# A change to a kernel

A Trainium2 kernel in raw Bass. Each change is traced through the code before it is run; then its result is given, and at the end why.

## The inputs

From the reference program:

~~~python
kernel_name = 'mk_gps_d2_gnn_r16_e6b60b'
~~~

The reference program's inputs, by name, type and shape:

~~~text
x: float32 [6250, 256]
src: int32 [100000]
dst: int32 [100000]
edge_attr_10: float32 [100000, 10]
edge_attr_4: float32 [100000, 4]
L0_gnn_W1: float32 [256, 1024]
L0_gnn_b1: float32 [1024]
L0_gnn_gamma: float32 [1024]
L0_gnn_beta: float32 [1024]
L0_gnn_W2: float32 [1024, 256]
L0_gnn_b2: float32 [256]
L0_mix_w_norm1: float32 [256]
L0_mix_w_qkv: float32 [256, 768]
L0_mix_w_out: float32 [256, 256]
L0_mix_b_out: float32 [256]
L0_mix_w_norm2: float32 [256]
L0_ffn_router_w1: float32 [256, 128]
L0_ffn_router_b1: float32 [128]
L0_ffn_router_w2: float32 [128, 6]
L0_ffn_router_b2: float32 [6]
L0_ffn_expert_w1: float32 [6, 256, 256]
L0_ffn_expert_b1: float32 [6, 256]
L0_ffn_expert_w2: float32 [6, 256, 256]
L0_ffn_expert_b2: float32 [6, 256]
L0_ffn_expert_w3: float32 [6, 256, 256]
L0_ffn_expert_b3: float32 [6, 256]
L1_gnn_w_00_0: float32 [64, 64]
L1_gnn_w_11_0: float32 [64, 64]
L1_gnn_w_01_1: float32 [64, 64]
L1_gnn_w_10_1: float32 [64, 64]
L1_gnn_fc_w1: float32 [10, 64]
L1_gnn_fc_w2: float32 [64, 1]
L1_mix_Wqkv: float32 [1536, 256]
L1_mix_Wout: float32 [256, 512]
L1_mix_bout: float32 [256]
L1_ffn_Wr: float32 [256, 8]
L1_ffn_br: float32 [8]
L1_ffn_W1: float32 [8, 256, 512]
L1_ffn_b1: float32 [8, 512]
L1_ffn_W2: float32 [8, 512, 256]
L1_ffn_b2: float32 [8, 256]
L1_ffn_gamma: float32 [256]
L1_ffn_beta: float32 [256]
~~~

## The kernel

This version passes the check below. Parts that the changes do not touch are left out, as marked.

~~~python
import math
from contextlib import ExitStack
import concourse.bass as bass
from concourse import mybir
F32 = mybir.dt.float32
I32 = mybir.dt.int32
U32 = mybir.dt.uint32
ALU = mybir.AluOpType
ACT = mybir.ActivationFunctionType
AX = mybir.AxisListType.X
ds = bass.ds
N, D, E = 6250, 256, 100000
P = 128
TN = 125
BN = 2 * TN
NB = N // BN
DC = D // P
WIN = 48
# ... lines 19 to 21 left out
NG = NTILE // 2
# ... lines 23 to 29 left out
NE0, RH0 = 6, 128
# ... lines 31 to 35 left out
JOB = 2 * P
CAP = 26 * JOB
NJ = (2 * N + NE0 * (JOB - 1)) // JOB
RW = 258
NPADS = NE0 + NJ - -(-2 * N // JOB)
ORDER5 = [NB - 2, NB - 1, *range(NB - 2)]
BATCHES = [*((b, b + 2) for b in range(0, NB - 7, 2)), *((b, b + 1) for b in range(NB - 7, NB))]
RING = 12
# ... lines 44 to 48 left out
class Steps:
    def __init__(self, sem, *names):
        self.sem, self.names, self.at = sem, names, 0
    def done(self, ins, name):
        assert self.names[self.at % len(self.names)] == name, (self.names, self.at, name)
        self.at += 1
        ins.then_inc(self.sem, 1)
    def wait(self, eng, i, name):
        value = i * len(self.names) + self.names.index(name) + 1
        if not isinstance(value, int) or value > 0:
            eng.wait_ge(self.sem, value)
# ... lines 60 to 62 left out
    def start(self, ins, u):
        ins.then_inc(self.sems[u], 16)
    def start_rows(self, e, dst, src, u):
        for part in (slice(0, CUT), slice(CUT, TN)):
            e.dma_start(dst[part], src[part]).then_inc(self.sems[u], 16)
    def wait(self, eng, u, h):
        value = 16 * self.per * (h + 1)
        if not isinstance(value, int) or value > 0:
            eng.wait_ge(self.sems[u], value)
def pipeline(eng, n, stages, unroll=2, loop=True):
    deepest = max(lag for _, lag in stages)
    steps = n + deepest
    first = deepest + unroll
    def one(s, k=None):
        for fn, lag in stages:
            i = s - lag
            if k is not None:
                fn(k * unroll + i, i % unroll, k + i // unroll)
            elif 0 <= i < n:
                fn(i, i % unroll, i // unroll)
    turns = max(0, (n - first) // unroll)
    if turns < 2 or not loop:
        first, turns = steps, 0
    for s in range(min(first, steps)):
        one(s)
    if turns:
        with eng.Fori(0, turns) as k:
            for u in range(unroll):
                one(first + u, k)
    for s in range(first + turns * unroll, steps):
        one(s)
def gps_kernel(nc, A, out):
    top = ExitStack()
    sem_names = iter(range(10000))
    def sem(name):
        return top.enter_context(nc.semaphore(f"{name}_{next(sem_names)}"))
# ... lines 99 to 101 left out
    class Phase:
# ... lines 103 to 110 left out
        def sb(self, name, shape, dt=F32):
            return self.ctx.enter_context(nc.sbuf_tensor(f"{self.name}_{name}", shape, dt))
        def sem(self, name):
            self.sems.append(nc.alloc_semaphore(name=f"{self.name}_{name}"))
            return self.sems[-1]
        def steps(self, name, *names):
            return Steps(self.sem(name), *names)
        def landing(self, name, slots, per=1):
            return Landing([self.sem(f"{name}{u}") for u in range(slots)], per)
    def sb(name, shape, dt=F32):
        return top.enter_context(nc.sbuf_tensor(name, shape, dt))
    def scratch(name, shape, dt=F32):
        return nc.dram_tensor(name, shape, dt).ap()
    def rows_of(dram, i):
        return dram[ds(i * BN, BN), :].rearrange("(t p) f -> p t f", t=2)
# ... lines 126 to 129 left out
    with top:
        ps = top.enter_context(nc.psum_tensor("ps", [P, 8, 512], F32))
        ident = sb("ident", [P, P])
        ones = sb("ones", [P, P])
        iota = sb("iota", [P, P])
# ... lines 135 to 148 left out
        s_w2 = sem("gin_w2")
# ... lines 150 to 152 left out
        hid = layer0.enter_context(nc.sbuf_tensor("gin_hid", [P, 2, HC, BN], F32))
        tables = top.enter_context(ExitStack())
# ... lines 155 to 165 stand in the diff
        x3_d = scratch("x3_d", (N, D))
        f3T_d = scratch("f3T_d", (2 * NB, P, DC * TN))
        f3_d = scratch("f3_d", (N, D))
        rel_d = scratch("rel_d", (P, NTILE))
        left_d = scratch("left_d", (P, NTILE))
        base_d = scratch("base_d", (1, NG), I32)
        emb_d = scratch("emb_d", (NTILE * P, 10))
        mix1_d = scratch("mix1_d", (P, DC * D))
        s_const = sem("const")
        s_tables = sem("tables")
        s_held = {engine: sem(f"held_{engine}") for engine in ("DVE", "PE", "Pool")}
        with nc.Block() as block:
            @block.gpsimd
            def _(e):
# ... lines 180 to 185 left out
                e.affine_select(out=ident[:, :], in_=ident[:, :], compare_op=ALU.not_equal, fill=1.0, base=0,
                                pattern=[[-1, P]], channel_multiplier=1).then_inc(s_const, 1)
# ... lines 188 to 199 left out
        def every(first, period, n):
            return [first + period * i for i in range(n)]
        def tile_of(dram, i):
            return dram[ds(i * TN, TN), :]
        def reach(edge, side):
# ... lines 205 to 211 stand in the diff
        CLOSES = [max(k for k in range(NTILE) if MEETS[k][0] <= b <= MEETS[k][1]) for b in range(NT)]
        WINS = [min(WIN, 4 * math.ceil((2 * SPAN * min((2 * g + 2) * P / E, 1.0) + 3) / 4)) for g in range(NG)]
# ... lines 214 to 220 left out
        with Phase("p0") as ph:
# ... lines 222 to 228 left out
            base = ph.sb("base", [P, NG])
# ... lines 230 to 237 left out
            mv = ph.sb("mv", [TN, NT, 2])
            pre = ph.sb("pre", [TN, 2, NT])
            rs = ph.sb("rs", [TN, 2, NT])
            shift = ph.sb("shift", [TN, NT])
            s_in, s_f, s_t, s_c, s_b, s_x, s_g, s_tab, s_fill = (ph.sem(n) for n in
# ... lines 243 to 246 left out
            xn_out = ph.sem("xn_out")
            pres = ph.steps("pres", "pre")
            root = ph.steps("root", "r0", "r1")
            shifted = ph.steps("shifted", "shift")
            normed = ph.steps("normed", *(str(t) for t in range(LT)))
            with nc.Block() as block:
                @block.sync
                def _(e):
# ... lines 255 to 258 left out
                    for k, name in enumerate(("src", "dst")):
                        e.dma_start(raw_i[0:full, k, :], A[name][0:full * RU].rearrange("(r u) -> r u", u=RU)).then_inc(s_in, 16)
# ... lines 261 to 287 left out
                def _(e):
                    e.memset(raw_i[full:RR, 0, :], 0).then_inc(s_fill, 1)
                    e.wait_ge(s_fill, 1)
                    e.memset(raw_i[full:RR, 1, :], -1).then_inc(s_fill, 1)
# ... lines 292 to 309 left out
                def _(e):
                    for b in range(NB // LB):
                        shifted.wait(e, b, "shift")
# ... lines 313 to 318 left out
                        for part in (slice(0, CUT), slice(CUT, TN)):
                            e.dma_start(spread(xn_d[0:N, :])[part, at, :], xn[part, at, :]).then_inc(xn_out, 16)
                    e.wait_ge(xn_out, 32 * (NB // LB))
                @block.vector
                def _(e):
                    box = [0]
                    s_v = ph.sem("v")
                    def step(ins):
                        chained(e, ins, s_v, box)
                    def row_stats(b):
                        x_in.wait(e, b, 0)
                        for k in range(LT * b, LT * (b + 1)):
                            ins = e.bn_stats(st[:, k, :], xin[:, k, :])
                        step(ins)
                        for k in range(2 * LB * b, 2 * LB * (b + 1)):
                            ins = e.bn_aggr(mv[:, k, :], st[:, k, :])
                        step(ins)
                        at = slice(2 * LB * b, 2 * LB * (b + 1))
                        step(e.tensor_scalar(pre[:, 0, at], mv[:, at, 1], 1.0, LN_EPS, ALU.mult, ALU.add))
                        pres.done(e.tensor_scalar(pre[:, 1, at], mv[:, at, 1], 1.0 + 1e-6, 1e-6 * LN_EPS,
                                                  ALU.mult, ALU.add), "pre")
# ... lines 340 to 350 left out
                    e.wait_ge(s_in, 2 * 16 * (1 + RR - full))
# ... lines 352 to 379 left out
                    first = lo_t[:, :].rearrange("p (g j) -> p g j", j=2)[:, :, 0]
# ... lines 381 to 404 left out
        with Phase("p3f") as ph:
# ... lines 406 to 412 left out
            s_rows, s_hot, s_sum, s_add = (ph.sem(n) for n in ("rows", "hot", "sum", "add"))
            s_idx, s_pe, s_dve, s_chain, s_own, s_end = (ph.sem(n) for n in ("idx", "go_pe", "go_dve", "chain", "own", "end"))
            with nc.Block() as block:
                @block.sync
                def _(e):
                    some = e.value_load(flag0[0:1, 0:1], min_val=0, max_val=E)
                    with e.If(some > 0):
                        e.wait_ge(s_tables, 3 * 16)
                        e.dma_start(lft[:, :], left_d).then_inc(s_own, 16)
                        e.dma_start(rows[:, :, :], xn_d[0:N, :].rearrange("(t p) f -> p t f", p=TN)).then_inc(s_own, 16)
# ... lines 423 to 491 left out
        def one_hot(e, to, offsets, w=WIN):
# ... lines 493 to 511 left out
        with Phase("g1") as ph:
# ... lines 513 to 516 left out
            ring = ph.sb("ring", [P, DC, RING1 + WIN])
# ... lines 518 to 523 left out
            spare = hT[:, :, :, :].rearrange("p u c n -> p (u c n)")
# ... lines 525 to 541 left out
            v1 = ph.sb("v1", [TN, 2, DC, P + HD0])
# ... lines 543 to 553 left out
            mix = ph.sb("mix", [P, DC, D])
# ... lines 555 to 606 left out
            mixed = ph.steps("mixed", "d0", "s0", "d1", "s1", "T", "mix")
# ... lines 608 to 629 left out
            scaled = ph.steps("scaled", "wr")
# ... lines 631 to 655 left out
            with nc.Block() as block:
# ... lines 657 to 733 left out
                            e.sem_inc(s_held["Pool"], 1)
# ... lines 735 to 813 left out
                def _(e):
# ... lines 815 to 843 left out
                        def step(ins):
                            chained(e, ins, s_split, turns)
# ... lines 846 to 891 left out
                        joined.done(e.tensor_tensor(to, to, ps[:, 2, 0:DC * HEAVY].rearrange("p (c n) -> p c n", c=DC), ALU.add), "add")
# ... lines 893 to 916 left out
                            folded.done(e.tensor_tensor(to, to, ring[:, :, RING1:RING1 + WIN], ALU.add), "pad")
# ... lines 918 to 938 left out
                        accd.done(e.tensor_tensor(kv_acc[:, :], kv_acc[:, :], ps[:, 3, 0:DC * (P + HD0)], ALU.add), "acc")
# ... lines 940 to 954 left out
                        mixed.done(e.tensor_copy(kvT[:, :, :], ps[:, 3, 0:DC * P].rearrange("p (c n) -> p c n", c=DC)), "T")
                    def mix_copy(i):
                        e.wait_ge(s_m, 2)
                        mixed.done(e.tensor_copy(mix[:, :, :], ps[:, 3, :].rearrange("p (c n) -> p c n", c=DC)), "mix")
# ... lines 959 to 1029 left out
                    def step(ins):
                        chained(e, ins, s_v, box)
                    box[0] = HC
                    e.wait_ge(s_v, HC)
                    b1, gamma, beta = (vecs[:, k, :] for k in range(3))
# ... lines 1035 to 1042 left out
                def _(e):
                    def count(g):
# ... lines 1045 to 1061 left out
                    def sums(g):
# ... lines 1063 to 1066 left out
                        if g // 2 in AFTER and bank_of(g // 2) == 2:
                            scaled.wait(e, 0, "wr")
# ... lines 1069 to 1078 left out
                    def turn_x(i):
                        xrs.wait(e, i, "t1")
                        xcopy.wait(e, i - 1, "T")
# ... lines 1082 to 1088 left out
                    def project_kv(t):
                        def stage(i):
                            xcopy.wait(e, i, "T")
# ... lines 1092 to 1106 left out
                    def outer_kv(i):
                        feat.wait(e, i, "k")
                        acts.wait(e, i, "v1")
                        accd.wait(e, i - 1, "acc")
# ... lines 1111 to 1118 left out
                    def mix_turn(i):
                        mixed.wait(e, 0, "s1")
# ... lines 1121 to 1123 left out
                    def mix_out(i):
                        mixed.wait(e, 0, "T")
# ... lines 1126 to 1128 left out
                    def denominators(i):
                        a_in.wait(e, i % AR, i // AR)
                        hsum.wait(e, i - 1, "h")
                        if i == 0:
                            mixed.wait(e, 0, "mix")
# ... lines 1134 to 1143 left out
                    def turn_weights(i):
                        if i == 0:
                            e.wait_ge(s_attr, 16 * (1 + RR - full))
                            joined.wait(e, NB - 1, "add")
                        rcopy.wait(e, i - 1, "T")
# ... lines 1149 to 1152 left out
                    def turn_emb(i):
                        if i == 0:
                            e.wait_ge(e_in, 16 * len(chunk_rows(0)))
                            rcopy.wait(e, ST - 1, "T")
                        ecopy.wait(e, i - 1, "embT")
                        eturn.done(e.transpose(ps[0:UU * K1, 2, 0:P], emb[:, i * UU * K1:(i + 1) * UU * K1], ident[:, :]), "turn")
                    def hidden_of(i):
                        if i == 0:
                            e.wait_ge(s_wb, 16 * UU)
                            acts.wait(e, NB - 1, "v1")
# ... lines 1163 to 1170 left out
                    def turn_h(i):
                        own_in.wait(e, i % SR, i // SR)
                        formed.wait(e, i - 1, "h")
                        if i == 0:
                            xcopy.wait(e, NB - 1, "T")
# ... lines 1176 to 1218 left out
        class RowNorm:
# ... lines 1220 to 1230 left out
            def row_stats(self, e, i, u, x):
                self.norm.wait(e, i - self.bufs, self.last)
                for t in range(self.tiles):
                    self.stats.done(e.bn_stats(self.st[:, u, t, :], x[:, t, :]), f"stats{t}")
                self.stats.wait(e, i, f"stats{self.tiles - 1}")
                e.sem_inc(s_held["DVE"], 1)
                for t in range(self.tiles):
                    self.stats.done(e.bn_aggr(self.mv[:, u, t, :], self.st[:, u, t, :]), f"aggr{t}")
                self.stats.wait(e, i, f"aggr{self.tiles - 1}")
                self.stats.done(e.tensor_scalar(self.pre[:, u, :], self.mv[:, u, :, 1], 1.0, LN_EPS,
                                                ALU.mult, ALU.add), "pre")
# ... lines 1242 to 1245 left out
            def scaled(self, e, u, t, dst, src):
                return e.tensor_scalar(dst, src, self.mv[:, u, t, 0:1], self.rs[:, u, t:t + 1],
                                       ALU.subtract, ALU.mult)
# ... lines 1249 to 1252 left out
        store1 = layer0.enter_context(nc.sbuf_tensor("store1", [TN, 2 * NB * D], F32))
        x1s = store1[:, :].rearrange("p (t f) -> p t f", t=2 * NB)
        s_w6 = sem("w6")
# ... lines 1256 to 1268 left out
        gates = layer0.enter_context(nc.sbuf_tensor("gates", [TN, NT, 2], F32))
        job_row = layer0.enter_context(nc.sbuf_tensor("job_row", [P, NJ], I32))
        job_expert = layer0.enter_context(nc.sbuf_tensor("job_expert", [P, NJ], I32))
        job_rank = layer0.enter_context(nc.sbuf_tensor("job_rank", [P, NJ], F32))
        with Phase("p5") as ph:
# ... lines 1274 to 1280 stand in the diff
            rw2 = ph.sb("rw2", [P, NE0])
            rb2 = ph.sb("rb2", [TN, NE0])
            rh = ph.sb("rh", [P, 2, BN])
            before = ph.sb("before", [TN, TN])
# ... lines 1285 to 1294 left out
            meta = ph.sb("meta", [TN, NT, 2])
            second = ph.sb("second", [TN, NT])
            picks = ph.sb("picks", [TN, 2, NT, NE0])
            chosen = ph.sb("chosen", [TN, 2, NT, NE0])
# ... lines 1299 to 1305 stand in the diff
            ends = ph.sb("ends", [P, NE0])
            lower = ph.sb("lower", [P, NE0, NE0])
            done = ph.sb("done", [P, NJ, NE0])
# ... lines 1309 to 1311 left out
            row = ph.sb("row", [P, NJ])
            tail = ph.sb("tail", [P, NE0], I32)
# ... lines 1314 to 1320 stand in the diff
            down = ph.steps("down", "rows")
            sums1 = ph.steps("sums", "b2", "x1")
            ln = RowNorm(ph, "ln", ("f0", "f1"))
            turn = ph.steps("turn", "turn")
# ... lines 1325 to 1329 left out
            shifted, gap = ph.steps("shifted", "logits"), ph.steps("gap", "gap")
# ... lines 1331 to 1333 left out
            placed = ph.steps("placed", "slots")
# ... lines 1335 to 1345 left out
            def ring(i):
                return 2 * (i % RING)
            def slot(i):
                return (i + 1) % 2
            def pad_rows(e, at, b):
                rows = jobs_d[ds(at, JOB), :].rearrange("(t p) f -> p t f", t=2)
                e.dma_start(rows[:, :, 0:D], blank[:, :, :]).then_inc(s_pad, 16)
                e.dma_start(rows[:, :, D:RW], pad[:, b, :, :]).then_inc(s_pad, 16)
# ... lines 1354 to 1358 left out
            with nc.Block() as block:
                @block.sync
                def _(e):
# ... lines 1362 to 1368 left out
                    for i in range(NB):
                        if i == 3:
                            e.wait_ge(s_k, 3)
# ... lines 1372 to 1385 left out
                    e.wait_ge(s_pad, 32 * NPADS)
                    for r in range(RING):
                        sent.wait(e, r, (NB - 1 - r) // RING)
                @block.scalar
                def _(e):
# ... lines 1391 to 1398 left out
                    def copy(i):
                        turn.wait(e, i, "turn")
# ... lines 1401 to 1410 left out
                    def exp_logits(b, lo, hi):
                        shifted.wait(e, b, "logits")
# ... lines 1413 to 1418 left out
                    e.wait_ge(s_k, 3)
# ... lines 1420 to 1422 left out
                def _(e):
# ... lines 1424 to 1436 left out
                    def turned(i):
                        ln.norm.wait(e, i, "f1")
                        copied.wait(e, i - 1, "cols")
# ... lines 1440 to 1446 stand in the diff
                        if i == 0:
# ... lines 1448 to 1450 left out
                        for c in range(DC):
                            mm = e.matmul(ps[:, 3, 0:BN], rw1[:, c, :], f1T[:, i % 2, c, :],
# ... lines 1453 to 1461 left out
                    def places(b, lo, hi):
                        marked.wait(e, b, "sofar")
                        placed.wait(e, b - 1, "slots")
# ... lines 1465 to 1470 left out
                    e.wait_ge(s_k, 2)
# ... lines 1472 to 1474 left out
                    e.matmul(ps[:, 6, 0:NE0], ones[0:TN, :], sofar[:, NT, :], start=True, stop=True)\
                     .then_inc(s_count, 1)
                @block.gpsimd
                def _(e):
                    e.memset(before[:, :], 1.0).then_inc(s_kv, 1)
                    e.memset(pad[:, :, :, :], 0.0).then_inc(s_kv, 1)
                    e.memset(blank[:, :, :], 0.0).then_inc(s_kv, 1)
                    e.iota(token[:, :], pattern=[[TN, NT]], base=0, channel_multiplier=1,
                           allow_small_or_imprecise_dtypes=True).then_inc(s_k, 1)
                    e.wait_ge(s_kv, 3)
                    e.affine_select(out=before[:, :], in_=before[:, :], compare_op=ALU.is_gt, fill=0.0, base=0,
# ... lines 1486 to 1491 stand in the diff
                        placed.wait(e, b, "slots")
                        e.sem_inc(s_held["Pool"], 1)
                        at = 2 * ORDER5[i] + t
                        sent.start(e.indirect_dma_start(
                            jobs_d, bass.IndirectOffsetOnAxis(ap=slots[:, k, at:at + 1], axis=0),
# ... lines 1497 to 1499 left out
                def _(e):
                    box = [0]
                    def step(ins):
                        chained(e, ins, s_v, box)
# ... lines 1504 to 1511 left out
                    e.wait_ge(s_k, 1)
                    step(e.tensor_copy(meta[:, :, 0], token[:, :]))
                    def x1_of(i):
# ... lines 1515 to 1522 left out
                        x1 = x1s[:, 2 * ORDER5[i]:2 * ORDER5[i] + 2, :]
                        sums1.done(e.scalar_tensor_tensor(x1, gb[:, u, :, :], 0.0, xp[:, u, :, :],
                                                          ALU.max, ALU.add), "x1")
# ... lines 1526 to 1536 stand in the diff
                        kept.done(e.tensor_tensor(lg[:, at:at + 2, :],
# ... lines 1538 to 1540 left out
                    def shift(b, lo, hi):
# ... lines 1542 to 1553 left out
                    def choose_first(b, lo, hi):
# ... lines 1555 to 1558 left out
                        step(e.tensor_tensor(prob[:, at, :], lg[:, at, :], wide(big[:, at], n), ALU.mult))
                        pick(0, at, n, meta[:, at, 1])
# ... lines 1561 to 1567 stand in the diff
                        gap.done(e.tensor_tensor(second[:, at], best[:, 1, at], best[:, 0, at], ALU.subtract), "gap")
                        step(e.tensor_tensor(taken[:, at, :], picks[:, 0, at, :], picks[:, 1, at, :], ALU.add))
# ... lines 1570 to 1576 left out
                    def place_rows(b, lo, hi):
# ... lines 1578 to 1580 left out
                                             ps[0:TN, 5, 0:n * NE0].rearrange("p (t x) -> p t x", x=NE0),
                                             region[0:TN, :].unsqueeze(1).broadcast_to([TN, n, NE0]), ALU.add))
# ... lines 1583 to 1589 stand in the diff
                        step(e.tensor_tensor(gates[:, at, 1], gates[:, at, 1], gates[:, at, 0], ALU.mult))
                    timeline(LAST_STEP, (POS, [(f1_of, 7), (x1_of, 6), (keep, 11)]),
                             (MARKS, [(at_batch(place_rows), 19), (at_batch(choose_second), 16),
                                      (at_batch(choose_first), 14), (at_batch(shift), 12)]))
                    e.wait_ge(s_count, 1)
# ... lines 1595 to 1611 left out
                    step(e.tensor_tensor(row[:, :], iota[:, 0:NJ], first_job[:, :], ALU.subtract))
                    step(e.tensor_scalar(row[:, :], row[:, :], float(JOB), None, ALU.mult))
                    step(e.scalar_tensor_tensor(row[:, :], expert[:, :], float(CAP), row[:, :], ALU.mult, ALU.add))
                    step(e.tensor_copy(job_row[:, :], row[:, :]))
                    step(e.tensor_scalar(expert[:, :], expert[:, :], float(NE0 - 1), None, ALU.min))
# ... lines 1617 to 1623 stand in the diff
            xT, h1, h2 = (flat[:, k * 2 * DC * JOB:(k + 1) * 2 * DC * JOB].rearrange("p (u c n) -> p u c n", u=2, c=DC)
                          for k in range(3))
# ... lines 1626 to 1640 stand in the diff
            copied = ph.steps("copied", "x")
# ... lines 1642 to 1650 stand in the diff
            mturn = ph.steps("mturn", "turn")
            mcopied = ph.steps("mcopied", "T")
            def section(u, k):
                return wj[:, u, k * WSEC:(k + 1) * WSEC].rearrange("p (c n) -> p c n", c=DC)
            with nc.Block() as block:
                @block.sync
                def _(e):
                    def load(j, u, h):
                        turn.wait(e, j - XB, "x")
                        ids.wait(e, j - XB, "to")
# ... lines 1661 to 1664 left out
                    for u in range(YB):
                        y_out.wait(e, u, (NJ - 1 - u) // YB)
                    def load_z(i, u, h):
                        mixed.wait(e, i - ZB, "b1")
                        for k in range(2):
# ... lines 1670 to 1679 stand in the diff
                        turn.wait(e, j, "x")
                        up[0].wait(e, j - 2, "mm")
                        copied.done(e.activation(xT[:, u, :, :], ps[:, 6, :].rearrange("p (c n) -> p c n", c=DC),
                                                 ACT.Copy), "x")
                    def relu(k, hk):
                        def stage(j, u, h):
                            up[k].wait(e, j, "mm")
                            up[k + 1].wait(e, j - 2, "mm")
                            for c in range(DC):
                                at = BSEC + k * DC + c
                                act[k].done(e.activation(hk[:, u, c, :], ps[:, 2 * k + u, c * JOB:(c + 1) * JOB],
                                                         ACT.Relu, bias=wj[:, j % WB, at:at + 1]), f"c{c}")
# ... lines 1692 to 1701 stand in the diff
                                                 acc[:, r, t, MUL:D].rearrange("p (i m) -> p i m", m=3))):
                                ln.norm.done(e.activation(to, x, ACT.Identity, bias=shift[:, r, t:t + 1],
# ... lines 1704 to 1720 stand in the diff
                        x_in.wait(e, j % XB, j // XB)
                        copied.wait(e, j - 1, "x")
                        for c in range(DC):
                            for t in range(2):
                                at = c * JOB + t * P
# ... lines 1726 to 1752 left out
                    def turned(i, u, h):
                        ln.norm.wait(e, i, "v1")
                        mcopied.wait(e, i - 2, "T")
                        if i == 0:
                            copied.wait(e, NJ - 1, "x")
# ... lines 1758 to 1764 stand in the diff
                @block.gpsimd
                def _(e):
                    def send(j, u, h):
                        ysum.wait(e, j, "y")
                        ids.wait(e, j, "to")
                        e.sem_inc(s_held["Pool"], 1)
                        for t in range(2):
                            y_out.start(e.indirect_dma_start(
# ... lines 1773 to 1778 stand in the diff
                    def prepare(j, u, h):
                        up[2].wait(e, j - WB, "mm")
                        x = e.value_load(job_expert[0:1, j:j + 1], min_val=0, max_val=NE0 - 1)
                        weights.done(e.tensor_copy(wj[:, j % WB, :],
                                                   wall[:, ds(x, 1), :].rearrange("p e w -> p (e w)")), "w")
                    def address(j, u, h):
                        x_in.wait(e, j % XB, j // XB)
                        y_out.wait(e, j % YB, j // YB - 1)
# ... lines 1787 to 1789 left out
                        ids.done(e.tensor_tensor(to[:, j % YB, :], goes[:, j % YB, :], xr[:, j % XB, :, D], ALU.add), "to")
                    def add_b3(j, u, h):
                        up[2].wait(e, j, "mm")
                        y_out.wait(e, j % YB, j // YB - 1)
                        ysum.done(e.tensor_tensor(yj[:, j % YB, :, :], ps[:, 4 + u, :].rearrange("p (t f) -> p t f", t=2),
                                                  wj[:, j % WB, 3 * WSEC:BSEC].unsqueeze(1).broadcast_to([P, 2, D]),
# ... lines 1796 to 1821 stand in the diff
        def weighted(e, to, hot, weights, j, w=WIN):
# ... lines 1823 to 1839 left out
        with Phase("p8f") as ph:
# ... lines 1841 to 1860 left out
            s_l, s_rows, s_hot, s_sum, s_add = (ph.sem(n) for n in ("l", "rows", "hot", "sum", "add"))
            s_idx, s_pe, s_dve, s_chain, s_act = (ph.sem(n) for n in ("idx", "go_pe", "go_dve", "chain", "go_act"))
            s_x2, s_mt, s_mm, s_y, s_st, s_go = (ph.sem(n) for n in ("x2", "mt", "mm", "y", "st", "go"))
            s_half = ph.sem("half")
            s_pad, s_eT, s_ec, s_hid, s_silu, s_w, s_wz = (ph.sem(n) for n in ("pad", "eT", "ec", "hid", "silu", "w", "wz"))
            with nc.Block() as block:
                @block.sync
                def _(e):
                    some = e.value_load(flag0[0:1, 0:1], min_val=0, max_val=E)
                    with e.If(some > 0):
# ... lines 1871 to 1875 left out
                        e.dma_start(emb_d[0:E, :], A["edge_attr_10"]).then_inc(s_pad, 16)
                        e.dma_start(emb_d[E:E + PADS, :], A["edge_attr_10"][0:PADS, :]).then_inc(s_pad, 16)
                        e.wait_ge(s_go, 1)
                        with e.Fori(0, NT) as i:
                            e.dma_start(x2, tile_of(xm_d[0:N, :], i)).then_inc(s_x2, 16)
                            e.wait_ge(s_y, 1)
                            e.sem_clear(s_y)
                            e.dma_start(tile_of(xm_d[N:2 * N, :], i), x2).then_inc(s_st, 16)
# ... lines 1884 to 1886 left out
                def _(e):
                    some = e.value_load(flag0[0:1, 0:1], min_val=0, max_val=E)
                    with e.If(some > 0):
                        e.memset(w1b[:, :, :], 0.0).then_inc(s_wz, 1)
                        e.wait_ge(s_pad, 32)
                        with e.Fori(0, NG) as g:
                            e.tensor_copy(now[:, :], idx[:, ds(g * 2, 2)]).then_inc(s_idx, 1)
# ... lines 1894 to 1907 left out
                def _(e):
                    some = e.value_load(flag0[0:1, 0:1], min_val=0, max_val=E)
                    with e.If(some > 0):
                        with e.Fori(0, NG) as g:
                            e.wait_ge(s_eT, 1)
                            e.activation(embT[:, :], ps[0:2 * K1, 2, 0:P], ACT.Copy).then_inc(s_ec, 1)
# ... lines 1914 to 1944 left out
                def _(e):
                    some = e.value_load(flag0[0:1, 0:1], min_val=0, max_val=E)
                    wt = wts[:, 0:NTILE, :].rearrange("p (g j) k -> p g j k", j=2)
                    with e.If(some > 0):
# ... lines 1949 to 1980 left out
                        with e.Fori(0, NT) as i:
                            e.tensor_copy(mt[:, :, :], msg[:, :, ds(i * TN, TN)]).then_inc(s_mt, 1)
                            e.wait_ge(s_x2, i * 16 + 16)
                            e.wait_ge(s_mm, i + 1)
                            e.tensor_copy(off[0:TN, 0:1], xm_root[:, ds(i, 1)]).then_inc(s_half, 1)
# ... lines 1986 to 1992 left out
        s_head = sem("head")
        with Phase("g2") as ph:
            GB, HR, LEAD, FIRST = 13, 7, 5, 0
            XI, XB, XR, FR = 5, 4, 8, 4
            ring = ph.sb("ring", [P, SL, RING1 + WIN])
# ... lines 1998 to 2001 left out
            base = ph.sb("base", [1, NG], I32)
# ... lines 2003 to 2014 left out
            v1 = half[0:TN, 14 * D:18 * D].rearrange("p (u n) -> p u n", u=2)
# ... lines 2016 to 2019 left out
            rs = ph.sb("rs", [TN, 2, H1])
            acc = ph.sb("acc", [P, IC, P])
# ... lines 2022 to 2024 left out
            a1 = ph.sb("a1", [P, IC, D])
            same = ph.sb("same", [P, P])
            bout = ph.sb("bout", [TN, D])
            deviation = ph.sb("deviation", [TN, NT])
            xmT = half[:, 0:XI * D].rearrange("p (u f) -> p u f", u=XI)[:, :, 0:DC * TN].rearrange("p u (c n) -> p u c n", c=DC)
# ... lines 2030 to 2046 left out
            scaled = ph.steps("scaled", "wr")
# ... lines 2048 to 2062 left out
            f_out, t_out = (Landing([sem(f"{n}{u}") for u in range(FR)]) for n in ("fo", "to"))
# ... lines 2064 to 2066 left out
            ln = RowNorm(ph, "ln", ("f",), tiles=1, bufs=XR)
            spread_of = ph.steps("spread", "dev")
            turn = ph.steps("turn", "turn")
# ... lines 2070 to 2151 left out
                        e.sem_inc(s_held["Pool"], 1)
# ... lines 2153 to 2268 left out
                        added.done(e.tensor_tensor(to, to, sums_of(bank_of(g)[0], w, bank_of(g)[1]), ALU.add), "add")
# ... lines 2270 to 2273 left out
                        folded.done(e.tensor_tensor(to, to, ring[:, :, RING1:RING1 + WIN], ALU.add), "pad")
# ... lines 2275 to 2426 left out
        with Phase("p11") as ph:
            FC = F1 // P
            w1 = ph.sb("w1", [P, 2, DC, F1])
            w2 = ph.sb("w2", [P, 2, FC, D])
            b1 = ph.sb("b1", [P, 2, FC])
# ... lines 2432 to 2434 left out
            gates = ph.sb("gates", [P, 2])
# ... lines 2436 to 2446 left out
            first = flat[0:1, at + 3 * NE1 + 2:at + 3 * NE1 + 4].rearrange("p (k a) -> p k a", k=2)
# ... lines 2448 to 2462 left out
            ln = RowNorm(ph, "ln", ("n0", "n1"))
            fin = ph.steps("fin", "beta", "gamma", "out")
            with nc.Block() as block:
                @block.sync
                def _(e):
# ... lines 2468 to 2478 left out
                    def store(i, u, h):
# ... lines 2480 to 2567 left out
                    def step(ins):
                        chained(e, ins, s_v, box)
# ... lines 2570 to 2661 left out
~~~

## The check

Each version is built for the chip and then run in the instruction-level simulator with its race detector on. The run must end, and the outputs must be finite and agree with the reference within bounds. A version can fail by a data race, a semaphore race, a deadlock, NaN or inf, wrong values, a read of memory that it has not written, or a refusal by the build. The simulator fills memory that was never written with NaN and refuses most reads of bytes that still belong to an earlier tile. The race detector takes semaphore waits and drains, with what follows from them, as order. Queue order serves between TensorE's matmuls and transposes, except in the row-tile case below; on another engine it does not order a compute instruction's write after an earlier compute instruction's read, whatever the distance. It also counts as data races, when nothing orders them, two engines on one PSUM bank and 32-partition quadrant, reads included; two matmuls from different row tiles of one tiling mode into one bank and quadrant; and two Pool instructions in which different Q7 cores both read or both write the same 16 partitions, the cores being counted from each operand's start partition. A wait on an engine's compute instruction covers its earlier compute instructions. Most reads of SBUF or PSUM bytes last written under another tensor's name are refused, padding included.

## Change 1, to the kernel above

~~~diff
--- before.py
+++ after.py
@@ -155,11 +155,13 @@
         base_i = tables.enter_context(nc.sbuf_tensor("base_i", [1, NG], I32))
         rel = tables.enter_context(nc.sbuf_tensor("rel_all", [P, NG, 2], F32))
         left = tables.enter_context(nc.sbuf_tensor("left_all", [P, NG, 2], F32))
+        NT, full = 2 * NB, 96
+        UNUSED = NE0 * CAP + (NPADS - NE0) * JOB
         xn_d = scratch("xn_d", (2 * N, D))
         q_d = scratch("q_d", (NB, P, DC * BN))
         xp_d = scratch("xp_d", (N, D))
         h1_d = scratch("h1_d", (NB, P, 8 * BN))
-        jobs_d = scratch("jobs_d", (NE0 * CAP + (NPADS - NE0) * JOB, RW))
+        jobs_d = scratch("jobs_d", (UNUSED + 2 * NT * (P - TN), RW))
         z_d = scratch("z_d", (2 * N + NPADS * JOB, D))
         xm_d = scratch("xm_d", (2 * N, D))
         xmT_d = scratch("xmT_d", (NB, P, DC * BN))
@@ -205,7 +207,6 @@
             p = edge / E
             edge = edge + side * (SPREAD * math.sqrt(E * p * (1 - p)) + 8)
             return N * min(max(edge / E, 0.0), 1.0) ** 2
-        NT, full = 2 * NB, 96
         MEETS = [(int(reach(k * P, -1)) // TN, min(int(reach(min(k * P + P, E) - 1, 1)), N - 1) // TN)
                  for k in range(NTILE)]
         OPENS = [min(k for k in range(NTILE) if MEETS[k][0] <= b <= MEETS[k][1]) for b in range(NT)]
@@ -1274,7 +1275,7 @@
             b2 = ph.sb("b2", [TN, D])
             xp = ph.sb("xp", [TN, 2, 2, D])
             gb = ph.sb("gb", [TN, 2, 2, D])
-            rows1 = ph.sb("rows1", [TN, 2 * RING, RW])
+            rows1 = ph.sb("rows1", [P, 2 * RING, RW])
             f1T = ph.sb("f1T", [P, 2, DC, BN])
             rw1 = ph.sb("rw1", [P, DC, RH0])
             rb1 = ph.sb("rb1", [P, 1])
@@ -1299,7 +1300,7 @@
             taken = ph.sb("taken", [TN, NT, NE0])
             sofar = ph.sb("sofar", [TN, NT + 1, NE0])
             place = ph.sb("place", [TN, 2, NT])
-            slots = ph.sb("slots", [TN, 2, NT], I32)
+            slots = ph.sb("slots", [P, 2, NT], I32)
             count = ph.sb("count", [P, NE0])
             over = ph.sb("over", [P, NE0, CAP // JOB])
             need = ph.sb("need", [P, NE0])
@@ -1314,7 +1315,7 @@
             blank = ph.sb("blank", [P, 2, D])
             pad = ph.sb("pad", [P, NPADS, 2, 2])
             s_w, s_z, s_k, s_kv, s_v, s_tail = (ph.sem(n) for n in ("w", "z", "k", "kv", "v", "tail"))
-            s_count, s_pad = ph.sem("count"), ph.sem("pad")
+            s_count, s_pad, s_spare = ph.sem("count"), ph.sem("pad"), ph.sem("spare")
             h_in, xp_in = ph.landing("h", 2), ph.landing("xp", 2)
             sent = ph.landing("sent", RING, 4)
             relu = ph.steps("relu", *(str(c) for c in range(HC)))
@@ -1440,7 +1441,7 @@
                         for c in range(DC):
                             for t in range(2):
                                 at = c * BN + t * TN
-                                mm = e.transpose(ps[:, 2, at:at + TN], rows1[:, ring(i) + t, c * P:(c + 1) * P],
+                                mm = e.transpose(ps[:, 2, at:at + TN], rows1[0:TN, ring(i) + t, c * P:(c + 1) * P],
                                                  ident[0:TN, 0:TN])
                         turn.done(mm, "turn")
                     def router(i):
@@ -1486,6 +1487,11 @@
                                     pattern=[[1, TN]], channel_multiplier=-1).then_inc(s_k, 1)
                     e.iota(pad[:, :, :, 0], pattern=[[JOB, NPADS], [P, 2]], base=N, channel_multiplier=1,
                            allow_small_or_imprecise_dtypes=True).then_inc(s_k, 1)
+                    e.wait_ge(s_k, 3)
+                    e.memset(rows1[96:P, :, :], 0.0).then_inc(s_spare, 1)
+                    e.iota(slots[96:P, :, :], pattern=[[(P - TN) * NT, 2], [P - TN, NT]], base=UNUSED - (TN - 96),
+                           channel_multiplier=1).then_inc(s_spare, 1)
+                    e.wait_ge(s_spare, 2)
                     def scatter(q):
                         i, t, k = q // 4, q // 2 % 2, q % 2
                         b = next(n for n, (lo, hi) in enumerate(BATCHES) if lo <= i < hi)
@@ -1526,11 +1532,13 @@
                         sums1.wait(e, i, "x1")
                         ln.row_stats(e, i, u, x1)
                     def f1_of(i):
+                        if i == 0:
+                            e.wait_ge(s_spare, 2)
                         ln.root.wait(e, i, "root")
                         turn.wait(e, i - RING, "turn")
                         sent.wait(e, i % RING, i // RING - 1)
                         for t in range(2):
-                            ln.norm.done(ln.scaled(e, i % 2, t, rows1[:, ring(i) + t, 0:D], x1s[:, 2 * ORDER5[i] + t, :]), f"f{t}")
+                            ln.norm.done(ln.scaled(e, i % 2, t, rows1[0:TN, ring(i) + t, 0:D], x1s[:, 2 * ORDER5[i] + t, :]), f"f{t}")
                     def keep(i):
                         logit.wait(e, i, "logits")
                         at = 2 * ORDER5[i]
@@ -1561,7 +1569,7 @@
                         r = ring(BATCHES[b][0])
                         step(e.scalar_tensor_tensor(prob[:, at, :], picks[:, 0, at, :], -2.0, prob[:, at, :],
                                                     ALU.mult, ALU.add))
-                        step(e.tensor_copy(rows1[:, r:r + n, D:D + 2], meta[:, at, :]))
+                        step(e.tensor_copy(rows1[0:TN, r:r + n, D:D + 2], meta[:, at, :]))
                     def choose_second(b, lo, hi):
                         at, n = slice(lo, hi), hi - lo
                         pick(1, at, n, big[:, at])
@@ -1583,7 +1591,7 @@
                         step(e.tensor_tensor(chosen[:, :, at, :], picks[:, :, at, :],
                                              keys[:, at, :].unsqueeze(1).broadcast_to([TN, 2, n, NE0]), ALU.mult))
                         step(e.tensor_reduce(place[:, :, at], chosen[:, :, at, :], AX, ALU.add))
-                        placed.done(e.tensor_copy(slots[:, :, at], place[:, :, at]), "slots")
+                        placed.done(e.tensor_copy(slots[0:TN, :, at], place[:, :, at]), "slots")
                         gap_exp.wait(e, b, "gap")
                         step(e.tensor_scalar(big[:, at], gates[:, at, 1], 1.0, None, ALU.add))
                         step(e.reciprocal(gates[:, at, 0], big[:, at]))
@@ -1617,7 +1625,7 @@
                     step(e.tensor_copy(job_expert[:, :], expert[:, :]))
                     step(e.tensor_scalar(job_rank[:, :], expert[:, :], -1.0, 8.0, ALU.mult, ALU.add))
         with Phase("p6") as ph:
-            WB, XB, YB, ZB = 3, 4, 4, 3
+            WB, XB, YB, ZB, AB = 3, 4, 4, 5, 4
             xr = ph.sb("xr", [P, XB, 2, RW])
             wj = ph.sb("wj", [P, WB, WW])
             flat = hid[:, :, :, :].rearrange("p u c n -> p (u c n)")
@@ -1626,15 +1634,16 @@
             yj = ph.sb("yj", [P, YB, 2, D])
             goes = ph.sb("goes", [P, YB, 2])
             to = ph.sb("to", [P, YB, 2], I32)
-            z = wj[0:TN, :, 0:4 * D].rearrange("p r (k t f) -> p r k t f", k=2, t=2)
-            acc = ph.sb("acc", [TN, ZB, 2, D])
-            xm = ph.sb("xm", [TN, ZB, 2, D])
-            xmT = ph.sb("xmT", [P, ZB, DC * BN])
+            z = wj[0:TN, :, :].rearrange("p r w -> p (r w)")[:, 0:ZB * 4 * D]\
+                .rearrange("p (r k t f) -> p r k t f", r=ZB, k=2, t=2)
+            acc = ph.sb("acc", [TN, AB, 2, D])
+            xm = ph.sb("xm", [TN, AB, 2, D])
+            xmT = ph.sb("xmT", [P, AB, DC * BN])
             x_in = ph.landing("xj", XB)
             y_out = ph.landing("yj", YB, 2)
             z_in = ph.landing("z", ZB, 4)
-            m_out = ph.landing("mo", ZB, 2)
-            t_out = ph.landing("to", ZB)
+            m_out = ph.landing("mo", AB, 2)
+            t_out = ph.landing("to", AB)
             weights = ph.steps("weights", "w")
             ids = ph.steps("ids", "goes", "to")
             turn = ph.steps("turn", "x")
@@ -1642,9 +1651,10 @@
             up = [ph.steps(n, "mm") for n in ("a", "b", "c")]
             act = [ph.steps(n, "c0", "c1") for n in ("ra", "rb")]
             ysum = ph.steps("ysum", "y")
-            mixed = ph.steps("mixed", "a0", "a1", "b0", "b1")
+            first = ph.steps("first", "g0", "g1", "a")
+            mixed = ph.steps("mixed", "b0", "b1")
             ln = RowNorm(ph, "ln", ("s0", "v0", "s1", "v1"), bufs=NB, mv=xm_mv, rs=xm_rs)
-            shift = ph.sb("shift", [TN, ZB, 2])
+            shift = ph.sb("shift", [TN, AB, 2])
             shifted = ph.steps("shifted", "shift")
             dev = ph.sb("dev", [TN, NB, 2])
             devs = ph.steps("devs", "dev")
@@ -1670,10 +1680,15 @@
                             z_in.start_rows(e, z[:, i % ZB, k, :, :], rows_of(z_d[k * N:(k + 1) * N, :], i), i % ZB)
                     def store(i, u, h):
                         ln.norm.wait(e, i, "v1")
-                        m_out.start_rows(e, rows_of(xm_d[0:N, :], i), xm[:, i % ZB, :, :], i % ZB)
-                    pipeline(e, NB, [(load_z, 0), (store, ZB - 1)], loop=False)
-                    for u in range(ZB):
-                        m_out.wait(e, u, (NB - 1 - u) // ZB)
+                        m_out.start_rows(e, rows_of(xm_d[0:N, :], i), xm[:, i % AB, :, :], i % AB)
+                    def store_T(i, u, h):
+                        mcopied.wait(e, i, "T")
+                        t_out.start(e.dma_start(xmT_d[ds(i, 1), :, :].rearrange("b p n -> (b p) n"),
+                                                xmT[:, i % AB, :]), i % AB)
+                    pipeline(e, NB, [(load_z, 0), (store, ZB - 1), (store_T, ZB)], loop=False)
+                    for u in range(AB):
+                        m_out.wait(e, u, (NB - 1 - u) // AB)
+                        t_out.wait(e, u, (NB - 1 - u) // AB)
                 @block.scalar
                 def _(e):
                     def copy_x(j, u, h):
@@ -1692,10 +1707,10 @@
                         return stage
                     pipeline(e, NJ, [(relu(1, h2), 2), (relu(0, h1), 1), (copy_x, 0)], loop=False)
                     def normed(i, u, h):
-                        r = i % ZB
+                        r = i % AB
                         shifted.wait(e, i, "shift")
-                        mturn.wait(e, i - ZB, "turn")
-                        m_out.wait(e, r, i // ZB - 1)
+                        mturn.wait(e, i - AB, "turn")
+                        m_out.wait(e, r, i // AB - 1)
                         for t in range(2):
                             for name, to, x in (("s", xm[:, r, t, 0:MUL], acc[:, r, t, 0:MUL]),
                                                 ("v", xm[:, r, t, MUL:D].rearrange("p (m i) -> p i m", m=3),
@@ -1704,17 +1719,12 @@
                                                           scale=ln.rs[:, i, t:t + 1]), f"{name}{t}")
                     def copy(i, u, h):
                         mturn.wait(e, i, "turn")
-                        t_out.wait(e, i % ZB, i // ZB - 1)
-                        mcopied.done(e.activation(xmT[:, i % ZB, :], ps[:, 6 + u, 0:2 * BN], ACT.Copy), "T")
-                        mcopied.wait(e, i, "T")
-                        t_out.start(e.dma_start(xmT_d[ds(i, 1), :, :].rearrange("b p n -> (b p) n"),
-                                                xmT[:, i % ZB, :]), i % ZB)
+                        t_out.wait(e, i % AB, i // AB - 1)
+                        mcopied.done(e.activation(xmT[:, i % AB, :], ps[:, 6 + u, 0:2 * BN], ACT.Copy), "T")
                     def deviation_of(i, u, h):
                         ln.stats.wait(e, i, "pre")
                         devs.done(e.activation(dev[:, i, :], ln.pre[:, i, :], ACT.Sqrt), "dev")
                     pipeline(e, NB, [(copy, 2), (normed, 1), (deviation_of, 0)], loop=False)
-                    for u in range(ZB):
-                        t_out.wait(e, u, (NB - 1 - u) // ZB)
                 @block.tensor
                 def _(e):
                     def turn_x(j, u, h):
@@ -1758,7 +1768,7 @@
                         for c in range(DC):
                             for t in range(2):
                                 at = c * BN + t * TN
-                                mm = e.transpose(ps[:, 6 + u, at:at + TN], xm[:, i % ZB, t, c * P:(c + 1) * P],
+                                mm = e.transpose(ps[:, 6 + u, at:at + TN], xm[:, i % AB, t, c * P:(c + 1) * P],
                                                  ident[0:TN, 0:TN])
                         mturn.done(mm, "turn")
                     pipeline(e, NB, [(turned, 0)], loop=False)
@@ -1773,6 +1783,16 @@
                                 z_d, bass.IndirectOffsetOnAxis(ap=to[:, j % YB, t:t + 1], axis=0),
                                 yj[:, j % YB, t, :], None), j % YB)
                     pipeline(e, NJ, [(send, 0)], loop=False)
+                    def first_gate(i, u, h):
+                        z_in.wait(e, i % ZB, i // ZB)
+                        ln.norm.wait(e, i - AB, "v1")
+                        for t in range(2):
+                            first.done(e.tensor_scalar(acc[:, i % AB, t, :], z[:, i % ZB, 0, t, :],
+                                                       gates[:, 2 * i + t, 0:1], None, ALU.mult), f"g{t}")
+                        first.wait(e, i, "g1")
+                        first.done(e.tensor_tensor(acc[:, i % AB, :, :], acc[:, i % AB, :, :],
+                                                   x1s[:, 2 * i:2 * i + 2, :], ALU.add), "a")
+                    pipeline(e, NB, [(first_gate, 0)], loop=False)
                 @block.vector
                 def _(e):
                     e.wait_ge(s_w6, 16 * NLOAD6)
@@ -1796,26 +1816,23 @@
                                                   ALU.add), "y")
                     pipeline(e, NJ, [(add_b3, 3), (address, 1), (prepare, 0)], loop=False)
                     def mix(i, u, h):
-                        r = i % ZB
-                        z_in.wait(e, r, i // ZB)
-                        ln.norm.wait(e, i - ZB, "v1")
-                        for k, name in enumerate("ab"):
-                            for t in range(2):
-                                if k:
-                                    mixed.wait(e, i, f"a{t}")
-                                mixed.done(e.scalar_tensor_tensor(
-                                    acc[:, r, t, :], z[:, r, k, t, :], gates[:, 2 * i + t, k:k + 1],
-                                    acc[:, r, t, :] if k else x1s[:, 2 * i + t, :], ALU.mult, ALU.add), f"{name}{t}")
+                        r = i % AB
+                        for t in range(2):
+                            first.wait(e, i, "a")
+                            mixed.done(e.scalar_tensor_tensor(
+                                acc[:, r, t, :], z[:, i % ZB, 1, t, :], gates[:, 2 * i + t, 1:2],
+                                acc[:, r, t, :], ALU.mult, ALU.add), f"b{t}")
+                    def stats_of(i, u, h):
                         mixed.wait(e, i, "b1")
-                        ln.row_stats(e, i, i, acc[:, r, :, :])
+                        ln.row_stats(e, i, i, acc[:, i % AB, :, :])
                     def shift_of(i, u, h):
                         devs.wait(e, i, "dev")
                         ln.root.done(e.reciprocal(ln.rs[:, i, :], dev[:, i, :]), "root")
                         ln.root.wait(e, i, "root")
-                        ln.norm.wait(e, i - ZB, "v1")
-                        shifted.done(e.scalar_tensor_tensor(shift[:, i % ZB, :], ln.mv[:, i, :, 0], -1.0, ln.rs[:, i, :],
+                        ln.norm.wait(e, i - AB, "v1")
+                        shifted.done(e.scalar_tensor_tensor(shift[:, i % AB, :], ln.mv[:, i, :, 0], -1.0, ln.rs[:, i, :],
                                                             ALU.mult, ALU.mult), "shift")
-                    pipeline(e, NB, [(shift_of, 1), (mix, 0)], loop=False)
+                    pipeline(e, NB, [(mix, 0), (shift_of, 1), (stats_of, 0)], loop=False)
         layer0.close()
         SL, WK, IC = 7, 4 * WIN, H1 * HD1 // P
         INNER = H1 * HD1
~~~

### Trace

1. The hunks, in order.
- `NT, full` move up, and `UNUSED` is new. `jobs_d` grows by `2 * NT * (P - TN)` rows.
- The old `NT, full` line goes.
- p5: `rows1` and `slots` grow from TN to P partitions. Semaphore `s_spare` is new.
- p5 PE: the transpose reads `rows1[0:TN]`.
- p5 Pool: a wait on `s_k`, a memset of `rows1[96:P]`, an iota into `slots[96:P]`, and a wait for both.
- p5 DVE: `f1_of(0)` waits for `s_spare` 2. Writes of `rows1` and `slots` are cut to `[0:TN]`.
- p6: ZB goes from 3 to 5, with AB = 4 for `acc`, `xm`, `xmT`, `shift`, `m_out` and `t_out`. `z` becomes a flat view of `wj`. `first` is a new chain, and `mixed` is only b0, b1.
- p6 SP: `store_T` takes over the `xmT_d` stores and the final `t_out` waits.
- p6 ACT: slot indices change; the DMA and tail waits go.
- p6 PE: the `xm` index changes.
- p6 Pool: `first_gate` is added after `send`.
- p6 DVE: `mix` keeps the second gate only. `stats_of` is split off and placed after `shift_of`.

2. Spare row addresses. NB = 6250 // 250 = 25 and NT = 50. The iota has `base=UNUSED - (TN - 96)` = UNUSED - 29. Partition 125 is channel 29, giving UNUSED. The steps are 150 over k and 3 over tiles, so partitions 125..127 cover UNUSED + 150k + 3t + {0,1,2}. The last is UNUSED + 150 + 147 + 2 = UNUSED + 299, and `jobs_d` has UNUSED + 300 rows. Every index is in bounds and unique, which also meets the Trainium skill's DMA page rule that indices within one scatter be unique. Real rows and pads stay below UNUSED.

3. Who writes partitions 96..124 of `slots`? The iota leaves placeholder numbers there. `slots[0:TN, :, at]` is then overwritten by `place_rows` before `placed.done`. `scatter` waits for `placed` of its batch. Could the DVE write land first? `f1_of` at lag 7 waits for `s_spare` 2, and `place_rows` comes at 19 on the same queue. The order is Pool iota, semaphore, DVE write, semaphore, scatter. Closed.

4. `rows1` gets its tail rows from `e.memset(rows1[96:P, :, :], 0.0)`, all 24 tiles and 258 columns. No NaN is left in 125..127. DVE writes columns 0:D in `f1_of` and D:D+2 in `choose_first` (lag 14), both after the `s_spare` wait. PE reads `[0:TN]` after `ln.norm` f1. The source operand of the scatter lies in lines left out; the printed index operand is `slots[:, k, at:at + 1]`, now 128 partitions like `rows1`.

5. Q7 cores. An operand that starts at 96 puts core 0 on 96..111, while the earlier full-height iota of `pad` puts core 6 there. Are the two unordered? `e.wait_ge(s_k, 3)` comes between: token iota 1, affine_select 2, pad iota 3. The three memsets were covered by `s_kv` 3. The memset and the new iota both start at 96, so the same core serves the same partitions. `s_spare` 2 is waited before the first scatter. No cycle arises, since Pool waits only for its own increments here.

6. Bounds of the new `z`. From `3 * WSEC:BSEC` broadcast to D columns, with WSEC = 512, BSEC = 1792. Biases fill 4 columns, as `BSEC + k * DC + c` shows, so WW is at least 1796. Then 3 * 1796 = 5388 floats against ZB * 4 * D = 5120. It fits. The name stays `wj`, so no stale-name read arises.

7. `z` now straddles the old `wj` slots. May a load overwrite weights in use? SP waits on every `y_out` slot first. `y_out` follows `send`, which waits for `ysum`, which follows the last `add_b3`. That waited for `up[2]`, after both relus and all of `prepare`. All users of `wj` are finished, whatever slot they used. The `z_d` rows have landed too.

8. `z` ring. One load is 2 k times 2 parts, 64 per use; `z_in` has per = 4. Pool waits `z_in.wait(e, i % ZB, i // ZB)`: i = 0 gives 64, i = 5 gives 128 on slot 0, i = 24 gives slot 4 at 320. DVE no longer waits on `z_in`; it waits for `first` "a" (3i + 3), which stands behind Pool's landing wait. Reuse is `mixed.wait(e, i - ZB, "b1")`: i = 4 gives 0 and is skipped, i = 5 gives 2. b1 follows "a", which follows g0 and g1, so both readers of `z` are done. Nor can a later load's increments meet an earlier wait.

9. `acc` ring, four slots. Pool's g0 for i = 4 overwrites slot 0 after `ln.norm.wait(e, 0, "v1")`. v1(0) follows shifted(0), devs(0) and stats "pre"(0), so ACT's and DVE's reads of slot 0 are over. `first.wait(e, i, "g1")` stands before the in-place add. DVE writes b0 after "a", and `stats_of` waits for b1. The value is x1 + g0 * z0 + g1 * z1, as before.

10. Legality on Pool. `acc`, `z`, `gates` and `x1s` are all SBUF, fp32, starting at partition 0; none is PSUM. Elementwise work there is slower than on VectorE, not wrong. `gates` and `x1s` were written in p5 under those names. The p11 rebinding of `gates` and `first` comes after this trace.

11. DVE and ACT order. DVE step 1 runs mix(1), shift_of(0), stats_of(1). shift_of(0) needs dev(0), from ACT step 0, which needs stats(0) from DVE step 0. ACT step 1 runs normed(0), then dev(1). mix(4) needs first(4), hence norm(0), from ACT step 1, which needs shift(0). At the tail, DVE step 25 has shift_of(24) only; dev(24) came at ACT step 24. No circle.

12. SP order: step s is load_z(s), store(s-4), store_T(s-5). Can ACT and SP block each other? copy(4) at ACT step 6 needs t_out slot 0, from store_T(0) at SP step 5. Before that stand load_z(5), needing mixed(0), and store(1), needing norm(1) at ACT step 2. normed(4) at ACT step 5 needs store(0), SP step 4. A middle trip, normed(12): it needs store(8) at SP step 12, behind load_z(12) needing mixed(7) and store_T(6) needing copy(6) at ACT step 8. All precede ACT step 13. Steps 25..29 finish store and store_T; the final waits reach i = 24 on slot 0 with h = 6, that is 224 on `m_out` and 112 on `t_out`. The count is met.

13. `xmT` and `xm`. `copy` waits for `t_out` i - 4 and `store_T` waits for `mcopied` i before the DMA. `normed` waits for both `mturn` and `m_out` of i - 4. PE reads `i % AB` after v1, and banks 6 + u are freed by `mcopied.wait(e, i - 2, "T")`. `shift` slot i % 4 is rewritten after v1(i - 4). The ACT tail waits moved to SP intact.

14. Space: the p6 growth is 2048 + 2048 + 2000 + 8 = 6104 bytes. Visible p6 tensors stay well below the limit of about 208 KiB, but several allocations are left out, so the total cannot be formed. `rows1` and `slots` cost nothing, since fewer partitions already reserved the same bytes. Five more semaphores in p6 and one in p5 are small against the 256 on the core, of which some are reserved; that total is not printed either.

15. Weighing: no fault remains in the printed lines. The riskiest new access is Pool's write of `acc` and read of `z`, with DVE following without its own landing wait; `first.wait(e, i, "a")` and `ln.norm.wait(e, i - AB, "v1")` close it. The next is the core remapping at partition 96, closed by `e.wait_ge(s_k, 3)`. What is left is the unseen space total and the hidden scatter operand. The forecast is a pass.

Verdict before the run: it passes the check (chance of passing: 86 in 100).

### Result

The version passed the check. It also gave the right result on a Trainium2 chip.

## Why change 1 passed

A near version failed with a data race:

~~~text
RaceCondition: Serialization hazard (Pool instruction with Q7 core 0 writing SBUF partitions 96-111 then Pool instruction with Q7 core 6 writing SBUF partitions 96-111): the earlier instruction is Pool instruction #842 and engine Pool is only synchronized with Pool instructions through #840 when the current instruction issues; two Q7 cores both reading, or both writing, the same 16 SBUF partitions at the same time can corrupt data and hang the Pool engine (seen on trn2 hardware). Make the Pool engine wait for the earlier instruction's completion before it issues the current one.
Earlier instruction:
[cut]
~~~

From that version to this one:

~~~diff
--- before.py
+++ after.py
@@ -1478,7 +1478,4 @@
                 @block.gpsimd
                 def _(e):
-                    e.memset(rows1[96:P, :, :], 0.0).then_inc(s_spare, 1)
-                    e.iota(slots[96:P, :, :], pattern=[[(P - TN) * NT, 2], [P - TN, NT]], base=UNUSED - (TN - 96),
-                           channel_multiplier=1).then_inc(s_spare, 1)
                     e.memset(before[:, :], 1.0).then_inc(s_kv, 1)
                     e.memset(pad[:, :, :, :], 0.0).then_inc(s_kv, 1)
@@ -1491,4 +1488,9 @@
                     e.iota(pad[:, :, :, 0], pattern=[[JOB, NPADS], [P, 2]], base=N, channel_multiplier=1,
                            allow_small_or_imprecise_dtypes=True).then_inc(s_k, 1)
+                    e.wait_ge(s_k, 3)
+                    e.memset(rows1[96:P, :, :], 0.0).then_inc(s_spare, 1)
+                    e.iota(slots[96:P, :, :], pattern=[[(P - TN) * NT, 2], [P - TN, NT]], base=UNUSED - (TN - 96),
+                           channel_multiplier=1).then_inc(s_spare, 1)
+                    e.wait_ge(s_spare, 2)
                     def scatter(q):
                         i, t, k = q // 4, q // 2 % 2, q % 2
~~~

The easiest place to break was the Pool prologue of p5. `e.memset(rows1[96:P, :, :], 0.0)` and the iota into `slots[96:P, :, :]` start at partition 96, so core 0 serves partitions 96-111. The full-height instructions, such as `e.memset(pad[:, :, :, :], 0.0)` and the iota into `pad`, start at 0, so core 6 serves them. The message states the rule: two cores must not both write the same 16 partitions unless Pool waits for the earlier instruction's completion.

In the passing version `e.wait_ge(s_k, 3)` stands before the two new instructions. It covers the token iota, the affine_select and the pad iota; the three memsets were covered by `s_kv` 3. `e.wait_ge(s_spare, 2)` then closes the other side before the scatters.

The near version issued both 96-start instructions first, with no wait before the full-height memsets. The message reports core 0 writing 96-111, then core 6, with Pool synchronized only through #840 while the earlier instruction is #842. The part of the message that names the two instructions is cut. The earlier one, with core 0 on 96-111, can only be one of the two that start at 96. The first write after them that puts core 6 on 96-111 is `e.memset(before[:, :], 1.0)`, whose 125 partitions include 96-111; `e.memset(pad[:, :, :, :], 0.0)` is the next.

The p6 `acc` ring holds through `first.wait(e, i, "a")` and `ln.norm.wait(e, i - AB, "v1")`.

The trace in hindsight. Step 5 decided it: it named the two core mappings and the wait between them. Steps 8 and 9 closed the new Pool and DVE sharing of `z` and `acc`.

Step 6 is loose: "WSEC = 512, BSEC = 1792" was inferred from slices, with `WW` in left-out lines; D = 256 and DC = 2 support it, and 3 * 1796 = 5388 against 5 * 1024 = 5120 recounts.

Step 14's sum, 2048 + 2048 + 2000 + 8 = 6104, recounts correctly; its "well below the limit" was a guess, with allocations left out. Step 4 left the scatter's source operand open. The pass settles both doubts for the build and the simulator, and the chip run gave the right result.

To carry over. When a Pool instruction is given operands that start at a partition other than 0, check that a completion wait or an explicit drain separates it from each Pool instruction that touches the same 16 partitions from another start, both reading or both writing, on both sides.
